# A change to a kernel

A Trainium2 kernel in Tile for eight cores. Each change is traced through the code before it is run; then its result is given, and at the end why.

## The inputs

From the reference program:

~~~python
kernel_name = 'mk_xattn_ffn_d1_seqx_r8_af38a8'
~~~

The reference program's inputs, by name, type and shape, before any split over the cores:

~~~text
x: bfloat16 [16, 256, 128]
ctx_1024: bfloat16 [16, 1601, 128]
L0_xattn_q_w: bfloat16 [128, 128]
L0_xattn_q_b: bfloat16 [128]
L0_xattn_k_w: bfloat16 [128, 128]
L0_xattn_k_b: bfloat16 [128]
L0_xattn_v_w: bfloat16 [128, 128]
L0_xattn_v_b: bfloat16 [128]
L0_xattn_o_w: bfloat16 [128, 128]
L0_xattn_o_b: bfloat16 [128]
L0_ffn_router_w: bfloat16 [8, 128]
L0_ffn_w1: bfloat16 [8, 128, 512]
L0_ffn_w2: bfloat16 [8, 512, 128]
~~~

## The kernel

This version passes the check below.

~~~python
import ml_dtypes
import numpy as np
from concourse import bass, mybir
from concourse.libnrt import CoreAddress, get_dma_mask_from_physical, logical_to_physical_core_id
F32 = mybir.dt.float32
BF = mybir.dt.bfloat16
I32 = mybir.dt.int32
AF = mybir.ActivationFunctionType
ALU = mybir.AluOpType
AX = mybir.AxisListType
ET = mybir.EngineType
NEG = -30000.0
SCALE = 8.0 ** -0.5
CAP = 1281.0
SAFE = 160.0
BIG = 3.0e38
def input_shard_spec():
    ax = ("core_a", "core_b", "hbm")
    return {"x": (ax, None, None), "ctx_1024": (ax, None, None)}
def _pack(cols):
    off, parts, n = {}, [], 0
    for k, a in cols.items():
        off[k] = (n, a.shape[1])
        n += a.shape[1]
        parts.append(a)
    return np.concatenate(parts, 1).astype(ml_dtypes.bfloat16), off
def _consts():
    p = np.arange(128)
    A, B = {}, {}
    pos = np.arange(256, dtype=np.float32)
    freq = 1.0 / 10000.0 ** (np.arange(4, dtype=np.float32) / 4)
    ang = pos[None, :] * freq[(p % 4)][:, None]
    sign = np.where(p % 8 < 4, -1.0, 1.0)[:, None]
    A["cos"] = np.cos(ang)
    A["sin"] = np.sin(ang) * sign
    A["hm"] = np.repeat((np.arange(4)[None, :] == ((p // 8) % 4)[:, None]).astype(float), 64, axis=1)
    A["hb"] = (np.arange(16)[None, :] == (p // 8)[:, None]).astype(float)
    m = np.zeros((128, 2, 2, 128))
    j = np.arange(128)
    for v in range(2):
        for hf in range(2):
            i = (32 * hf + p % 32)[:, None]
            ok = ((j < 64) & (j >= i) & (v == 0)) | ((j >= 64) & (j - 64 <= i))
            m[:, v, hf] = np.where(ok, 0.0, NEG)
    B["mask"] = m.reshape(128, 512)
    B["irep"] = (np.arange(32)[None, :] == (p % 32)[:, None]).astype(float)
    B["triu"] = (p[:, None] < p[None, :]).astype(float)
    B["ones"] = np.ones((128, 128))
    e = np.zeros((4, 32))
    for hh in range(4):
        e[hh, 8 * hh : 8 * hh + 8] = 1.0
    B["eo"] = np.broadcast_to(e.reshape(1, 128), (128, 128))
    mq = np.zeros((128, 2, 128))
    i = (p % 64)[:, None]
    for v in range(2):
        ok = ((j < 64) & (j >= i) & (v == 0)) | ((j >= 64) & (j - 64 <= i))
        mq[:, v] = np.where(ok, 0.0, NEG)
    B["irq"] = (np.arange(64)[None, :] == (p % 64)[:, None]).astype(float)
    B["mq"] = mq.reshape(128, 256)
    return _pack(A), _pack(B)
def kernel(tc, ins, outs):
    nc = tc.nc
    x, ctx = ins["x"], ins["ctx_1024"]
    out = outs[0]
    (caA, offA), (caB, offB) = _consts()
    tabA = nc.inline_tensor(caA, name="tabA")
    tabB = nc.inline_tensor(caB, name="tabB")
    rmask = np.zeros((8, 64), np.float32)
    for r in range(8):
        for q in range(8):
            rmask[r, q * 8 : q * 8 + 8] = 1.0 if q < r else 0.0
    rtab = nc.inline_tensor(rmask, name="rtab")
    groups = [list(range(8))]
    with (
        tc.sbuf_pool(name="sb", bufs=1) as sb,
        tc.psum_pool(name="pbig", bufs=1) as pbig,
        tc.psum_pool(name="psm", bufs=2) as psm,
        tc.manual_schedule(engines={ET.PE, ET.Activation, ET.DVE, ET.Pool}),
    ):
        V, P_, T = nc.vector, nc.gpsimd, nc.tensor
        nc.scalar.preload_act_table_set("natural_log_exp_and_others")
        xt = sb.tile([128, 2, 2, 128], BF, name="xt")
        ct = sb.tile([128, 2, 2, 128], BF, name="ct")
        cA = sb.tile([128, caA.shape[1]], BF, name="cA")
        cB = sb.tile([128, caB.shape[1]], BF, name="cB")
        wn = sb.tile([128, 4, 128], BF, name="wn")
        rwn = sb.tile([8, 128], BF, name="rwn")
        w1 = sb.tile([128, 8, 512], BF, name="w1")
        w2 = sb.tile([128, 8, 4, 128], BF, name="w2")
        rm = sb.tile([1, 8, 8], F32, name="rm")
        brow = sb.tile([128, 2, 2, 128], BF, name="brow")
        bv = sb.tile([128, 128], BF, name="bv")
        bo = sb.tile([128, 128], BF, name="bo")
        def C(k):
            if k in offA:
                a, n = offA[k]
                return cA[:, a : a + n]
            a, n = offB[k]
            return cB[:, a : a + n]
        def big(tag, shape, name):
            return pbig.tile(shape, F32, name=name, tag=tag)
        def sm(shape, name, dt=F32):
            return psm.tile(shape, dt, name=name, tag="sm")
        nc.sync.dma_start(out=xt[:], in_=x.rearrange("b (p j) d -> p b j d", j=2))
        nc.scalar.dma_start(out=ct[:], in_=ctx[:, 0:256, :].rearrange("b (p j) d -> p b j d", j=2))
        nc.sync.dma_start(out=wn[:, 1, :], in_=ins["L0_xattn_k_w"][:, :])
        nc.scalar.dma_start(out=wn[:, 0, :], in_=ins["L0_xattn_q_w"][:, :])
        nc.sync.dma_start(out=cA[:], in_=tabA[:, :])
        nc.sync.dma_start(out=wn[:, 2, :], in_=ins["L0_xattn_v_w"][:, :])
        nc.sync.dma_start(out=cB[:], in_=tabB[:, :])
        nc.sync.dma_start(out=wn[:, 3, :], in_=ins["L0_xattn_o_w"][:, :])
        w1d, w2d = ins["L0_ffn_w1"], ins["L0_ffn_w2"]
        for q in range(2):
            nc.sync.dma_start(out=w1[:, 4 * q : 4 * q + 4, :], in_=w1d[4 * q : 4 * q + 4].rearrange("e h f -> h e f"))
        for q in range(2):
            nc.sync.dma_start(
                out=w2[:, 4 * q : 4 * q + 4], in_=w2d[4 * q : 4 * q + 4].rearrange("e (p c) h -> p e c h", c=4)
            )
        pid = nc.sync.partition_id()
        nc.sync.dma_start(out=rm[:].rearrange("o a b -> o (a b)"), in_=rtab[bass.ds(pid, 1), :])
        idp = sb.tile([128, 256], BF, name="idp")
        ident = idp[:, 0:128]
        wz = sb.tile([128, 512], BF, name="wz")
        vx = sb.tile([128, 2, 4, 4, 160], BF, name="vx")
        ctxT = sb.tile([128, 2, 320], BF, name="ctxT")
        kT = sb.tile([128, 2, 320], BF, name="kT")
        epsc = sb.tile([128, 1], F32, name="epsc")
        alls = sb.tile([128, 8, 2, 256], BF, name="alls")
        lgp = sb.tile([128, 4, 16], F32, name="lgp")
        rep = sb.tile([128, 4, 8], F32, name="rep")
        onef = sb.tile([1, 128], F32, name="onef")
        onr = sb.tile([128, 256], BF, name="onr")
        mhalf = sb.tile([128, 2], F32, name="mhalf")
        ebase = sb.tile([128, 1], F32, name="ebase")
        U32 = mybir.dt.uint32
        V.memset(wz[:].bitcast(U32), 0)
        V.memset(brow[:].rearrange("o i v d -> o (i v d)").bitcast(U32), 0)
        V.memset(idp[:].bitcast(U32), 0)
        P_.memset(bv[:].bitcast(U32), 0)
        P_.memset(bo[:].bitcast(U32), 0)
        def row_load(k, dst):
            P_.dma_start(out=dst, in_=ins[f"L0_xattn_{k}_b"].rearrange("(o d) -> o d", o=1))
        row_load("k", brow[0:1, 1, 0, :])
        row_load("q", brow[0:1, 0, 0, :])
        P_.affine_select(
            out=ident, in_=ident, compare_op=ALU.not_equal, fill=1.0, base=0, pattern=[[-1, 128]], channel_multiplier=1
        )
        P_.affine_select(
            out=idp[:, 128:256].rearrange("p (a h e) -> p a h e", h=2, e=4),
            in_=idp[:, 128:256].rearrange("p (a h e) -> p a h e", h=2, e=4),
            compare_op=ALU.not_equal,
            fill=1.0,
            base=-4,
            pattern=[[-8, 16], [4, 2], [-1, 4]],
            channel_multiplier=1,
        )
        row_load("v", bv[0:1, :])
        row_load("o", bo[0:1, :])
        P_.dma_start(out=rwn[:], in_=ins["L0_ffn_router_w"][:, :])
        P_.memset(ebase[:], float(np.exp(SCALE)))
        P_.memset(lgp[:], BIG)
        P_.memset(rep[:], BIG)
        P_.memset(onef[:], 1.0)
        P_.memset(mhalf[:], -0.5)
        V.memset(epsc[:], 1e-5)
        V.memset(onr[:], 1.0)
        V.memset(ctxT[:, :, 0:64], 0.0)
        V.memset(kT[:, :, 0:64], 0.0)
        vz = vx[:, 0].rearrange("p b c d -> p (b c d)").bitcast(U32)
        V.memset(vz[:, 0:768], 0)
        nc.scalar.copy(
            vz[:, 768:1280].rearrange("p (a c) -> p a c", c=256),
            wz[:].bitcast(U32).unsqueeze(1).to_broadcast([128, 2, 256]),
        )
        wT = sb.tile([128, 2, 256], BF, name="wT")
        wvo = sb.tile([128, 2, 128], BF, name="wvo")
        xnT = sb.tile([128, 2, 256], BF, name="xnT")
        xn = sb.tile([128, 4, 128], BF, name="xn")
        st = sb.tile([128, 4, 6], F32, name="st")
        mv = sb.tile([128, 4, 2], F32, name="mv")
        rs = sb.tile([128, 4], F32, name="rs")
        qr = sb.tile([128, 2, 256], BF, name="qr")
        qx = sb.tile([128, 2, 4, 4, 64], BF, name="qx")
        sq = sb.tile([128, 2, 2, 256], BF, name="sq")
        ra = sb.tile([128, 2, 2, 2, 256], BF, name="ra")
        ke = sb.tile([128, 2, 256], BF, name="ke")
        hmv = C("hm").rearrange("p (h q) -> p h q", h=4)
        csv = cA[:, 0:512].rearrange("p (v s) -> p v s", v=2)
        def warm(dst, n=1):
            for _ in range(n):
                T.matmul(dst, wz[:, 0:128], wz[:], start=True, stop=True, skip_group_check=True)
        def tiles(b):
            return (2 * b, 2 * b + 1)
        def bsl(b):
            return slice(2 * b, 2 * b + 2)
        def ctx_T(b, cp):
            pc = sm([128, 2, 128], f"pc{b}", BF)
            for j in range(2):
                T.transpose(pc[:, j, :], ct[:, b, j, :], ident)
            cp(ctxT[:, b, 64:320].rearrange("d (p j) -> d j p", j=2), pc[:])
        def ln1_bn(b):
            for i in tiles(b):
                V.bn_stats(st[:, i, :], xt[:, b, i % 2, :])
        def ln1_aggr(b):
            for i in tiles(b):
                V.bn_aggr(mv[:, i, :], st[:, i, :])
        def ln1_rs(b):
            nc.scalar.activation(rs[:, bsl(b)], mv[:, bsl(b), 1], AF.Ln, bias=epsc[:], scale=1.0)
            nc.scalar.activation(rs[:, bsl(b)], rs[:, bsl(b)], AF.Exp, scale=-0.5)
        def ln1_apply(b, eng):
            for i in tiles(b):
                eng.tensor_scalar(
                    xn[:, i, :], xt[:, b, i % 2, :], mv[:, i, 0:1], rs[:, i : i + 1], ALU.subtract, ALU.mult
                )
        def x_T(b, cp):
            px = sm([128, 2, 128], f"px{b}", BF)
            for j in range(2):
                T.transpose(px[:, j, :], xn[:, 2 * b + j, :], ident)
            cp(xnT[:, b, :].rearrange("d (p j) -> d j p", j=2), px[:])
        def bias_mm(pq, i):
            for v in range(2):
                T.matmul(pq[:, v, :], brow[:, i, v, :], onr[:], start=(v == 0), stop=False, skip_group_check=True)
        def proj(pq, i, rhs):
            for v in range(2):
                T.matmul(
                    pq[:, v, :],
                    wT[:, i, 128 * v : 128 * v + 128],
                    rhs,
                    start=False,
                    stop=True,
                    skip_group_check=True,
                )
        def rope(eng, src, i, b, dst, cs):
            eng.tensor_tensor(ra[:, i, b, :, cs], src[:, :, cs], csv[:, :, cs], ALU.mult)
            eng.tensor_tensor(dst, ra[:, i, b, 0, cs], ra[:, i, b, 1, cs], ALU.add)
        def expand_q(b, t0, t1):
            n = t1 - t0
            src = qr[:, b, 64 * t0 : 64 * t1].rearrange("p (t q) -> p t q", q=64)
            V.tensor_tensor(
                qx[:, b, t0:t1],
                src.unsqueeze(2).to_broadcast([128, n, 4, 64]),
                hmv.unsqueeze(1).to_broadcast([128, n, 4, 64]),
                ALU.mult,
            )
        flag = sb.tile([1, 2], I32, name="flag")
        pns, oks = {}, {}
        def squares(b):
            V.tensor_tensor(sq[:, 0, b], kT[:, b, 64:320], kT[:, b, 64:320], ALU.mult)
            V.tensor_tensor(sq[:, 1, b], qr[:, b], qr[:, b], ALU.mult)
        def check_a(b):
            pn = pns[b] = sm([128, 512], f"pn{b}")
            for i in range(2):
                for j in range(2):
                    T.matmul(
                        pn[:, 16 * (2 * i + j) : 16 * (2 * i + j) + 16],
                        sq[:, i, b, 128 * j : 128 * j + 128],
                        C("hb"),
                        start=True,
                        stop=True,
                    )
        def check_b1(b):
            mx = oks[b, 0] = sb.tile([128, 1], F32, name=f"mx{b}")
            V.tensor_reduce(mx[:], pns[b][:, 0:64], axis=AX.X, op=ALU.max)
        def check_b2(b):
            ok = oks[b] = sb.tile([128, 1], BF, name=f"ok{b}")
            V.tensor_scalar(ok[:], oks[b, 0][:], SAFE, None, ALU.is_le)
        def check_c(b):
            T.matmul(pns[b][0:1, 256:257], oks[b][:], C("ones")[:, 0:1], start=True, stop=True)
            V.tensor_copy(flag[:, b : b + 1], pns[b][0:1, 256:257])
        def v_mm(b):
            pv = sm([128, 4, 4, 4, 8], f"pv{b}")
            T.matmul(
                pv[:].rearrange("k t g h d -> k t (g h d)"),
                onr[:, 0:128],
                bv[:].unsqueeze(1).to_broadcast([128, 4, 128]),
                start=True,
                stop=False,
                skip_group_check=True,
            )
            for t in range(4):
                T.matmul(
                    pv[:, t].rearrange("k g h d -> k (g h d)"),
                    ctxT[:, b, 64 * t : 64 * t + 128],
                    wvo[:, 0, :],
                    start=False,
                    stop=True,
                    skip_group_check=True,
                )
            return pv
        def v_evac(b, pv, cp):
            cp(
                vx[:, b].rearrange("k t g x -> k (t g) x").rearrange("k a (h x) -> k a h x", x=40)[:, :, :, 0:8],
                pv[:].rearrange("k t g h d -> k (t g) h d"),
            )
        maskv = C("mask").rearrange("p (v f k) -> p v f k", v=2, f=2)
        mqv = C("mq").rearrange("p (v k) -> p v k", v=2)
        irep, irq, eo = C("irep"), C("irq"), C("eo")
        Pt, Sd = {}, {}
        def mask_mm(b, tp, gp):
            S = Sd[b, tp, gp] = big("AB"[gp], [128, 2, 2, 4, 64], f"S{b}{tp}{gp}")
            for ti in range(2):
                for half in range(2):
                    v = 1 if (tp == 0 and ti == 0) else 0
                    for gi in range(2):
                        r = slice(32 * (2 * gp + gi), 32 * (2 * gp + gi) + 32)
                        T.matmul(
                            S[:, gi, ti, :, 32 * half : 32 * half + 32],
                            maskv[r, v, half, :],
                            irep[r, :].unsqueeze(1).to_broadcast([32, 4, 32]),
                            start=(half == 0 and ti == 0),
                            stop=False,
                            skip_group_check=True,
                        )
        def kq_mm(b, tp, gp):
            S = Sd[b, tp, gp]
            for ti in range(2):
                t = 2 * tp + ti
                for gi in range(2):
                    r = slice(32 * (2 * gp + gi), 32 * (2 * gp + gi) + 32)
                    T.matmul(
                        S[:, gi, ti],
                        kT[r, b, 64 * t : 64 * t + 128],
                        qx[r, b, t],
                        start=False,
                        stop=(ti == 1),
                        skip_group_check=True,
                    )
        def exps(b, tp, gp):
            P = Pt[b, tp, gp] = sb.tile([128, 2, 2, 4, 64], BF, name=f"P{b}{tp}{gp}")
            nc.scalar.activation(P[:], Sd[b, tp, gp][:], AF.Exp, scale=SCALE)
        def scores(b, tp, gp):
            mask_mm(b, tp, gp)
            kq_mm(b, tp, gp)
            exps(b, tp, gp)
        def mask_rows(S, tp, h):
            r = slice(64 * h, 64 * h + 64)
            for t0, t1, v in ((0, 1, 1), (1, 2, 0)) if tp == 0 else ((0, 2, 0),):
                T.matmul(
                    S[:, t0:t1],
                    mqv[r, v, :],
                    irq[r, :].unsqueeze(1).to_broadcast([64, 4 * (t1 - t0), 64]),
                    start=(t0 == 0),
                    stop=False,
                    skip_group_check=True,
                )
        def true_max(b):
            Q = sm([128, 2, 4, 64], "Q")
            for tp in range(2):
                for g in range(4):
                    r = slice(32 * g, 32 * g + 32)
                    mask_rows(Q[:], tp, g % 2)
                    for ti in range(2):
                        t = 2 * tp + ti
                        T.matmul(
                            Q[:, ti],
                            kT[r, b, 64 * t : 64 * t + 128],
                            qx[r, b, t],
                            start=False,
                            stop=(ti == 1),
                            skip_group_check=True,
                        )
                    m = sb.tile([128, 512], F32, name="fm", tag="fm")
                    D = sb.tile([128, 512], F32, name="fd", tag="fd")
                    V.tensor_copy(D[:], Q[:].rearrange("k t h q -> k (t h q)"))
                    P_.partition_all_reduce(m[:], D[:], 128, bass.bass_isa.ReduceOp.max)
                    V.tensor_tensor(D[:], D[:], m[:], ALU.subtract)
                    P_.tensor_tensor(
                        Pt[b, tp, g // 2][:, g % 2].rearrange("k t h q -> k (t h q)"),
                        ebase[:].to_broadcast([128, 512]),
                        D[:],
                        ALU.pow,
                    )
        def guard(b):
            (rv,) = nc.values_load_multi_w_load_instructions(
                flag[0:1, b : b + 1], engines=[ET.PE, ET.DVE, ET.Pool], min_val=0, max_val=128
            )[1]
            with tc.If(rv < 128, preferred_fallthrough_block=False):
                true_max(b)
        cn = sb.tile([128, 2, 256], BF, name="cn")
        cds = {}
        def pv_den(b, tp):
            cd = cds[b, tp] = big(f"C{tp}", [128, 2, 128], f"cd{b}{tp}")
            for hh in range(4):
                for g in range(4):
                    T.matmul(
                        cd[32 * g : 32 * g + 32, 1, :],
                        eo[:, 32 * hh : 32 * hh + 32],
                        Pt[b, tp, g // 2][:, g % 2, :, hh, :],
                        start=(hh == 0),
                        stop=False,
                        skip_group_check=True,
                    )
            for hh in range(4):
                for ti in range(2):
                    t = 2 * tp + ti
                    for g in range(4):
                        T.matmul(
                            cd[32 * g : 32 * g + 32, 0, 64 * ti : 64 * ti + 64],
                            vx[:, b, t, g, 32 * hh : 32 * hh + 32],
                            Pt[b, tp, g // 2][:, g % 2, ti, hh, :],
                            start=False,
                            stop=(hh == 3 and ti == 1),
                            skip_group_check=True,
                        )
        def norm(b, tp):
            cd = cds[b, tp]
            ts = slice(128 * tp, 128 * tp + 128)
            rd = sb.tile([128, 128], F32, name=f"rd{b}{tp}")
            V.reciprocal(rd[:], cd[:, 1, :])
            V.tensor_tensor(cn[:, b, ts], cd[:, 0, :], rd[:], ALU.mult)
        x1 = sb.tile([128, 4, 128], F32, name="x1")
        hb = sb.tile([128, 4, 128], BF, name="hb")
        hT = sb.tile([128, 2, 256], BF, name="hT")
        acc = sb.tile([128, 4, 128], F32, name="acc")
        st2 = sb.tile([128, 4, 6], F32, name="st2")
        mv2 = sb.tile([128, 4, 2], F32, name="mv2")
        ve = sb.tile([128, 4], F32, name="ve")
        rs2 = sb.tile([128, 4], F32, name="rs2")
        r1 = sb.tile([128, 4], F32, name="r1")
        m1 = sb.tile([128, 4], F32, name="m1")
        x1T = sb.tile([128, 2, 256], F32, name="x1T")
        rwT = sb.tile([128, 8], BF, name="rwT")
        rcT = sb.tile([128, 8], F32, name="rcT")
        m8 = sb.tile([128, 4, 8], F32, name="m8")
        mr = sb.tile([128, 4, 16], F32, name="mr")
        M = sb.tile([128, 4, 8], BF, name="M")
        sh = sb.tile([128, 4], F32, name="sh")
        Gp = sb.tile([128, 4, 8], F32, name="Gp")
        def cnj(b):
            return cn[:, b, :].rearrange("d (p j) -> d j p", j=2)
        rwp = {}
        def router_a():
            prw = rwp[0] = sm([128, 8], "prw")
            T.matmul(prw[:], rwn[:], ident[0:8, 0:8], start=True, stop=False, skip_group_check=True)
            nc.scalar.mul(rwT[:], prw[:], -1.0 / 128)
        def router_b():
            T.matmul(rwp[0][:], C("ones"), rwT[:], start=False, stop=True, skip_group_check=True)
            nc.scalar.copy(rcT[:], rwp[0][:])
        pops = {}
        def x1_pre(b):
            pp = pops[b] = sm([128, 2, 2, 128], f"po{b}")
            kw = dict(stop=False, skip_group_check=True)
            T.matmul(pp[:, 0], ident, xt[:, b], start=True, **kw)
            T.matmul(
                pp[:, 0], onr[:, 0:128], bo[:].unsqueeze(1).to_broadcast([128, 2, 128]), start=False, **kw
            )
            T.matmul(pp[:, 1], bo[:], onr[:], start=False, **kw)
            for j in range(2):
                T.matmul(pp[:, 1, j], xt[:, b, j, :], ident, start=False, **kw)
        def x1_mm(b):
            pp = pops[b]
            kw = dict(start=False, stop=True, skip_group_check=True)
            for j in range(2):
                T.matmul(pp[:, 0, j], cnj(b)[:, j, :], wvo[:, 1, :], **kw)
            T.matmul(pp[:, 1], wvo[:, 1, :], cnj(b), **kw)
        def x1_evac(b, cp):
            cp(x1[:, bsl(b)], pops[b][:, 0])
        def x1T_evac(b, cp):
            cp(x1T[:, b, :].rearrange("d (j p) -> d j p", j=2), pops[b][:, 1])
        def logit_mm(b):
            pl = sm([128, 2, 8], f"pl{b}")
            for j in range(2):
                T.matmul(pl[:, j, :], x1T[:, b, 128 * j : 128 * j + 128], rcT[:], start=True, stop=True)
            return pl
        def top_cp(b, pl):
            V.tensor_copy(lgp[:, bsl(b), 0:8], pl[:])
        def top_a(b):
            for i in tiles(b):
                V.max(m8[:, i, :], lgp[:, i, 0:8])
            V.tensor_copy(rep[:, bsl(b), 0:2], m8[:, bsl(b), 0:2])
        def top_b(b):
            for i in tiles(b):
                V.match_replace(
                    out=mr[:, i, :], in_to_replace=rep[:, i, :], in_values=lgp[:, i, :], imm_value=-BIG
                )
            V.tensor_scalar(M[:, bsl(b)], mr[:, bsl(b), 0:8], -BIG, 0.5, ALU.is_equal, ALU.mult)
        def ln2_stats(b):
            for i in tiles(b):
                V.bn_stats(st2[:, i, :], pops[b][:, 0, i % 2])
            for i in tiles(b):
                V.bn_aggr(mv2[:, i, :], st2[:, i, :])
        def ln2_rs(b):
            V.tensor_scalar(ve[:, bsl(b)], mv2[:, bsl(b), 1], 1e-5, None, ALU.add)
            P_.tensor_tensor(rs2[:, bsl(b)], ve[:, bsl(b)], mhalf[:], ALU.pow)
        def ln2_apply(b):
            for i in tiles(b):
                V.tensor_scalar(
                    hb[:, i, :], x1[:, i, :], mv2[:, i, 0:1], rs2[:, i : i + 1], ALU.subtract, ALU.mult
                )
        def h_T(b, cp):
            ph = sm([128, 2, 128], f"ph{b}", BF)
            for j in range(2):
                T.transpose(ph[:, j, :], hb[:, 2 * b + j, :], ident)
            cp(hT[:, b, :].rearrange("d (j p) -> d j p", j=2), ph[:])
        def acc_init(b):
            P_.tensor_scalar(r1[:, bsl(b)], rs2[:, bsl(b)], 1.0, None, ALU.add)
            P_.tensor_tensor(m1[:, bsl(b)], rs2[:, bsl(b)], mv2[:, bsl(b), 0], ALU.mult)
            for i in tiles(b):
                P_.tensor_scalar(
                    acc[:, i, :], x1[:, i, :], r1[:, i : i + 1], m1[:, i : i + 1], ALU.mult, ALU.subtract
                )
        def gate_a(b):
            P_.tensor_tensor(sh[:, bsl(b)], m8[:, bsl(b), 0], m8[:, bsl(b), 1], ALU.add)
            P_.tensor_scalar(sh[:, bsl(b)], sh[:, bsl(b)], 0.5, None, ALU.mult)
            for i in tiles(b):
                P_.tensor_scalar(
                    Gp[:, i, :], lgp[:, i, 0:8], sh[:, i : i + 1], rs2[:, i : i + 1], ALU.subtract, ALU.mult
                )
        def gate_b(b):
            nc.scalar.activation(Gp[:, bsl(b)], Gp[:, bsl(b)], AF.Tanh)
        def gate_c(b):
            V.scalar_tensor_tensor(Gp[:, bsl(b)], Gp[:, bsl(b)], 1.0, M[:, bsl(b)], ALU.add, ALU.mult)
        w1v = w1[:].rearrange("h e (p c) -> h e c p", c=4)
        fin = sb.tile([128, 4, 128], BF, name="fin")
        G = sb.tile([128, 4, 8], F32, name="G")
        hids = {}
        def mm1(b, e):
            k = (8 * b + e) % 3
            hid = hids[b, e] = sb.tile([128, 4, 256], BF, name="hid", tag="hid", bufs=16)
            if k < 2:
                parts = [(big("AB"[k], [128, 4, 256], "H"), 0, 4)]
            else:
                parts = [(big(f"C{i}", [128, 2, 256], "Hc"), 2 * i, 2 * i + 2) for i in range(2)]
            for H, c0, c1 in parts:
                for c in range(c0, c1):
                    T.matmul(H[:, c - c0, :], w1v[:, e, c, :], hT[:, b, :], start=True, stop=True)
                nc.scalar.activation(hid[:, c0:c1], H[:], AF.Silu)
        def mm2(b, e, js, O=None):
            hid = hids[b, e]
            if O is None:
                O = sm([128, len(js), 128], "O")
            for n, j in enumerate(js):
                for c in range(4):
                    T.matmul(
                        O[:, n, :], hid[:, c, 128 * j : 128 * j + 128], w2[:, e, c, :], start=(c == 0), stop=(c == 3)
                    )
            for n, j in enumerate(js):
                i = 2 * b + j
                dst = fin if e == 7 else acc
                V.scalar_tensor_tensor(
                    dst[:, i, :], O[:, n, :], G[:, i, e : e + 1], acc[:, i, :], ALU.mult, ALU.add
                )
        lo, hi, al = slice(0, 128), slice(128, 256), slice(0, 256)
        sc = nc.scalar.copy
        vc = V.tensor_copy
        wvp = big("A", [128, 256], "wvp")
        wzp = big("B", [128, 512], "wzp")
        wkp = big("C0", [128, 256], "wkp")
        wqp = big("C1", [128, 256], "wqp")
        warm(wzp[:], 5)
        ln1_bn(0)
        ln1_aggr(0)
        ln1_bn(1)
        ln1_aggr(1)
        ctx_T(0, vc)
        ln1_rs(0)
        ln1_rs(1)
        T.matmul(wkp[:], wn[:, 1, :], idp[:], start=True, stop=True)
        sc(wT[:, 1, :], wkp[:])
        T.matmul(wqp[:], wn[:, 0, :], idp[:], start=True, stop=True)
        sc(wT[:, 0, :], wqp[:])
        ctx_T(1, sc)
        warm(wzp[:], 1)
        pk0 = big("B", [128, 2, 256], "pk0")
        bp = brow[:].rearrange("o i v (a h d) -> o i v a h d", h=2, d=4)
        for h in range(2):
            vc(bp[0:1, :, 1, :, h, :], bp[0:1, :, 0, :, 1 - h, :])
        ln1_apply(0, V)
        bias_mm(pk0, 1)
        proj(pk0, 1, ctxT[:, 0, 64:320])
        x_T(0, sc)
        ln1_apply(1, P_)
        pq0 = big("C0", [128, 2, 256], "pq0")
        bias_mm(pq0, 0)
        proj(pq0, 0, xnT[:, 0, :])
        for i in range(2):
            T.matmul(wvp[:, 128 * i : 128 * i + 128], wn[:, 2 + i, :], ident, start=True, stop=True)
        sc(wvo[:].rearrange("p a b -> p (a b)"), wvp[:])
        rope(V, pk0, 1, 0, kT[:, 0, 64:192], lo)
        rope(V, pq0, 0, 0, qr[:, 0, lo], lo)
        expand_q(0, 0, 2)
        pk1 = sm([128, 2, 256], "pk1")
        bias_mm(pk1, 1)
        proj(pk1, 1, ctxT[:, 1, 64:320])
        sc(ke[:], pk1[:])
        x_T(1, sc)
        mask_mm(0, 0, 0)
        pv0 = v_mm(0)
        v_evac(0, pv0, sc)
        kq_mm(0, 0, 0)
        exps(0, 0, 0)
        rope(V, pk0, 1, 0, kT[:, 0, 192:320], hi)
        rope(V, pq0, 0, 0, qr[:, 0, hi], hi)
        scores(0, 0, 1)
        pq1 = big("C1", [128, 2, 256], "pq1")
        bias_mm(pq1, 0)
        proj(pq1, 0, xnT[:, 1, :])
        wz2 = sm([128, 512], "wz2")
        warm(wz2[:], 2)
        expand_q(0, 2, 4)
        squares(0)
        rope(P_, ke[:], 1, 1, kT[:, 1, 64:320], al)
        P_.memset(vx[:, 1].rearrange("p b c d -> p (b c d)").bitcast(U32), 0)
        check_a(0)
        scores(0, 1, 0)
        V.tensor_tensor(ra[:, 0, 1], pq1[:], csv, ALU.mult)
        check_b1(0)
        V.tensor_tensor(qr[:, 1, :], ra[:, 0, 1, 0], ra[:, 0, 1, 1], ALU.add)
        check_b2(0)
        expand_q(1, 0, 4)
        scores(0, 1, 1)
        check_c(0)
        pv1 = v_mm(1)
        v_evac(1, pv1, sc)
        scores(1, 0, 0)
        guard(0)
        squares(1)
        check_a(1)
        check_b1(1)
        check_b2(1)
        scores(1, 0, 1)
        check_c(1)
        wz6 = big("C1", [128, 512], "wz6")
        warm(wz6[:], 3)
        scores(1, 1, 0)
        pv_den(0, 0)
        scores(1, 1, 1)
        pv_den(0, 1)
        x1_pre(0)
        guard(1)
        norm(0, 0)
        norm(0, 1)
        router_a()
        nc.scalar.preload_act_table_set("silu_and_others")
        x1_mm(0)
        ln2_stats(0)
        ln2_rs(0)
        pv_den(1, 0)
        router_b()
        x1T_evac(0, sc)
        x1_evac(0, sc)
        pv_den(1, 1)
        norm(1, 0)
        pl0 = logit_mm(0)
        norm(1, 1)
        x1_pre(1)
        wz5 = big("A", [128, 512], "wz5")
        warm(wz5[:], 2)
        ln2_apply(0)
        x1_mm(1)
        h_T(0, sc)
        acc_init(0)
        top_cp(0, pl0)
        top_a(0)
        mm1(0, 0)
        top_b(0)
        gate_a(0)
        x1T_evac(1, vc)
        pl1 = logit_mm(1)
        mm1(0, 1)
        ln2_stats(1)
        ln2_rs(1)
        top_cp(1, pl1)
        top_a(1)
        top_b(1)
        x1_evac(1, sc)
        mm1(0, 2)
        gate_b(0)
        pcnt = sm([1, 8], "pcnt")
        for i in range(4):
            T.matmul(pcnt[:], C("ones")[:, 0:1], M[:, i, :], start=(i == 0), stop=(i == 3))
        mine = sb.tile([1, 8], F32, name="mine")
        V.tensor_copy(mine[:], pcnt[:])
        every = sb.tile([1, 8, 8], F32, name="every")
        ev = sb.tile([1, 8, 8], F32, name="ev")
        offs = sb.tile([1, 8], F32, name="offs")
        mm1(0, 3)
        with tc.collective(replica_groups=groups, shared_outs=[every[:]], sems=1) as cc:
            (recv,) = cc.sems
            n = cc.remote_dma_broadcast_einops(every[:], mine[:], remote_sem=recv, repeat="R p f -> S p R f")
            ln2_apply(1)
            h_T(1, vc)
            gate_a(1)
            pr = sm([128, 4, 8], "pr")
            for b in range(2):
                for j in range(2):
                    i = 2 * b + j
                    terms = [(C("triu"), M[:, 2 * b, :]), (C("triu"), M[:, 2 * b + 1, :])]
                    if j == 1:
                        terms.append((ident, M[:, 2 * b, :]))
                    if b == 1:
                        terms += [(C("ones"), M[:, 0, :]), (C("ones"), M[:, 1, :])]
                    for k, (l, r) in enumerate(terms):
                        T.matmul(pr[:, i, :], l, r, start=(i == 0 and k == 0), stop=False, skip_group_check=True)
            gate_b(1)
            mm1(0, 4)
            cc.wait_inc(recv, n, acquire=[every[:]])
        acc_init(1)
        P_.memset(alls[:].rearrange("p a b c -> p (a b c)").bitcast(U32), 0)
        V.tensor_tensor(ev[:], every[:], rm[:], ALU.mult)
        V.tensor_reduce(offs[:], ev[:].rearrange("o r e -> o e r"), axis=AX.X, op=ALU.add)
        T.matmul(
            pr[:], onef[:], offs[:].unsqueeze(1).to_broadcast([1, 4, 8]), start=False, stop=True, skip_group_check=True
        )
        gate_c(0)
        gate_c(1)
        V.scalar_tensor_tensor(G[:], pr[:], 0.5 * CAP, Gp[:], ALU.is_lt, ALU.mult)
        mm1(0, 5)
        mm1(0, 6)
        mm1(0, 7)
        for e in range(8):
            mm1(1, e)
            mm2(0, e, (0, 1))
        for e in range(8):
            O = sm([128, 2, 128], "O") if e % 4 < 2 else big(f"C{e % 2}", [128, 2, 128], "O")
            mm2(1, e, (0, 1), O)
        pieces = (("b0", slice(1, 8)), ("b1", slice(1, 4)), ("b1", slice(4, 8)))
        finv = fin[:].rearrange("p i d -> p (i d)")
        def region(piece, t, r):
            if piece == "b0":
                return (t[:, r, 0], finv[:, 0:256])
            return (t[:, r, 1], finv[:, 256:512])
        with tc.collective(replica_groups=groups, shared_outs=[alls[:]], sems=3) as cc:
            for stage in ((0,), (1, 2)):
                for arm in tc.SwitchCoreId([ET.Pool], n=128):
                    lg0 = arm.logical - arm.logical % 8
                    rank = arm.logical % 8
                    t_phys = logical_to_physical_core_id(lg0)
                    if rank == 0:
                        if stage[0] == 0:
                            cc.wait_entry_barrier(synchronizes=[])
                        for k in stage:
                            piece, rr = pieces[k]
                            tot = 0
                            for r in range(rr.start, rr.stop):
                                m = get_dma_mask_from_physical(logical_to_physical_core_id(lg0 + r), t_phys)
                                tot += bin(m).count("1")
                            cc.wait_inc(cc.sems[k], tot, acquire=[region(piece, alls, rr)[0]])
                    else:
                        t = CoreAddress.from_physical(t_phys)
                        for k in stage:
                            piece, rr = pieces[k]
                            if rr.start <= rank < rr.stop:
                                dst, src = region(piece, alls, rank)
                                cc.remote_dma(
                                    dst,
                                    src,
                                    remote_sem=cc.sems[k],
                                    pid=t.pnc,
                                    routing_id=t.rid,
                                    dma_engine_mask=get_dma_mask_from_physical(arm.pa.phys, t_phys),
                                )
        ov = out.rearrange("(r b) (p j) d -> b p r (j d)", b=2, j=2)
        nc.sync.dma_start(out=ov[0, :, 1:8], in_=alls[:, 1:8, 0])
        for b in range(2):
            nc.scalar.dma_start(
                out=out[b].rearrange("(p j) d -> p j d", j=2), in_=fin[:, 2 * b : 2 * b + 2, :]
            )
        nc.sync.dma_start(out=ov[1, :, 1:4], in_=alls[:, 1:4, 1])
        nc.sync.dma_start(out=ov[1, :, 4:8], in_=alls[:, 4:8, 1])
~~~

## The check

Each version is built for the chip and then run in the instruction-level simulator with its race detector on. The run must end, and the outputs must be finite and agree with the reference within bounds. A version can fail by a data race, a semaphore race, a deadlock, NaN or inf, wrong values, a read of memory that it has not written, or a refusal by the build. The simulator fills memory that was never written with NaN and refuses most reads of bytes that still belong to an earlier tile. Tile gives a tile its slot at its first write; tiles of one tag take their slots in the order in which the code first writes them, while other ready work may be reordered; a deadlock over slots is found when the kernel is built.

## Change 1, to the kernel above

~~~diff
--- before.py
+++ after.py
@@ -12,7 +12,7 @@
 NEG = -30000.0
 SCALE = 8.0 ** -0.5
 CAP = 1281.0
-SAFE = 160.0
+SAFE = 110.0
 BIG = 3.0e38
 def input_shard_spec():
     ax = ("core_a", "core_b", "hbm")
@@ -402,12 +402,17 @@
                             stop=(hh == 3 and ti == 1),
                             skip_group_check=True,
                         )
+        rds = {}
+        def recip(b, tp, act):
+            rd = rds[b, tp] = sb.tile([128, 128], F32, name=f"rd{b}{tp}")
+            if act:
+                nc.scalar.activation(rd[:], cds[b, tp][:, 1, :], AF.Ln)
+                nc.scalar.activation(rd[:], rd[:], AF.Exp, scale=-1.0)
+            else:
+                V.reciprocal(rd[:], cds[b, tp][:, 1, :])
         def norm(b, tp):
-            cd = cds[b, tp]
             ts = slice(128 * tp, 128 * tp + 128)
-            rd = sb.tile([128, 128], F32, name=f"rd{b}{tp}")
-            V.reciprocal(rd[:], cd[:, 1, :])
-            V.tensor_tensor(cn[:, b, ts], cd[:, 0, :], rd[:], ALU.mult)
+            V.tensor_tensor(cn[:, b, ts], cds[b, tp][:, 0, :], rds[b, tp][:], ALU.mult)
         x1 = sb.tile([128, 4, 128], F32, name="x1")
         hb = sb.tile([128, 4, 128], BF, name="hb")
         hT = sb.tile([128, 2, 256], BF, name="hT")
@@ -432,10 +437,10 @@
         def router_a():
             prw = rwp[0] = sm([128, 8], "prw")
             T.matmul(prw[:], rwn[:], ident[0:8, 0:8], start=True, stop=False, skip_group_check=True)
-            nc.scalar.mul(rwT[:], prw[:], -1.0 / 128)
+            V.tensor_scalar(rwT[:], prw[:], -1.0 / 128, None, ALU.mult)
         def router_b():
             T.matmul(rwp[0][:], C("ones"), rwT[:], start=False, stop=True, skip_group_check=True)
-            nc.scalar.copy(rcT[:], rwp[0][:])
+            V.tensor_copy(rcT[:], rwp[0][:])
         pops = {}
         def x1_pre(b):
             pp = pops[b] = sm([128, 2, 2, 128], f"po{b}")
@@ -458,7 +463,7 @@
         def x1T_evac(b, cp):
             cp(x1T[:, b, :].rearrange("d (j p) -> d j p", j=2), pops[b][:, 1])
         def logit_mm(b):
-            pl = sm([128, 2, 8], f"pl{b}")
+            pl = big(f"C{b}", [128, 2, 8], f"pl{b}")
             for j in range(2):
                 T.matmul(pl[:, j, :], x1T[:, b, 128 * j : 128 * j + 128], rcT[:], start=True, stop=True)
             return pl
@@ -622,33 +627,37 @@
         check_c(1)
         wz6 = big("C1", [128, 512], "wz6")
         warm(wz6[:], 3)
+        router_a()
         scores(1, 1, 0)
+        scores(1, 1, 1)
+        router_b()
         pv_den(0, 0)
-        scores(1, 1, 1)
+        recip(0, 0, False)
         pv_den(0, 1)
+        recip(0, 1, True)
         x1_pre(0)
         guard(1)
         norm(0, 0)
         norm(0, 1)
-        router_a()
-        nc.scalar.preload_act_table_set("silu_and_others")
         x1_mm(0)
         ln2_stats(0)
         ln2_rs(0)
         pv_den(1, 0)
-        router_b()
+        recip(1, 0, True)
         x1T_evac(0, sc)
         x1_evac(0, sc)
         pv_den(1, 1)
         norm(1, 0)
+        recip(1, 1, True)
+        nc.scalar.preload_act_table_set("silu_and_others")
         pl0 = logit_mm(0)
-        norm(1, 1)
         x1_pre(1)
         wz5 = big("A", [128, 512], "wz5")
         warm(wz5[:], 2)
         ln2_apply(0)
+        norm(1, 1)
+        h_T(0, vc)
         x1_mm(1)
-        h_T(0, sc)
         acc_init(0)
         top_cp(0, pl0)
         top_a(0)
~~~

### Trace

1. Inventory, in diff order.
- `SAFE` goes from 160 to 110; it feeds `check_b2` and so the flag that `guard` reads.
- `recip` is new: it writes SBUF `rd{b}{tp}` on VectorE, or on ScalarE as Ln then Exp(-x); `norm` keeps only the multiply.
- `router_a` and `router_b` evacuate PSUM on VectorE instead of ScalarE.
- `logit_mm` takes tag `C0` or `C1` instead of `sm`.
- `router_a`/`router_b` move before `pv_den(0, 0)`, which now follows `scores(1, 1, 1)`.
- `recip` calls are inserted; the silu table preload moves after `recip(1, 1, True)`; `norm(1, 1)` moves after `ln2_apply(0)`; `h_T(0, vc)` moves before `x1_mm(1)`.

2. `SAFE` and the range of Ln. `check_a` sums 8 squares per head through `hb`; a flag of 128 means every squared norm of q and k is at most 110. By Cauchy-Schwarz |q·k| ≤ 110, so the exponent is at most 110·0.3536 = 38.9. One term lies between about 1.3e-17 and 7.8e-17·1e33 = 7.8e16. That last product is better written directly: e^38.9 is about 7.8e16. A column sums at most 128 keys, so the denominator stays below about 1.0e19. The old 160 allowed e^56.6, near 4e24. The new denominators are positive normal fp32 numbers, and the smaller `SAFE` narrows their range. The Trainium skill does not say where the Ln table saturates.

3. The other branch: does a taken `guard` give Ln a zero? `true_max` subtracts the partition maximum and raises `ebase` to a value ≤ 0, so each column holds a term of 1 and the denominator lies in [1, 128]. `guard(0)` stands before `pv_den(0, 0)`, and `guard(1)` before `pv_den(1, 0)`, so each `recip` sees the rewritten `Pt`. No zero or infinity reaches Ln.

4. Are the bytes of `cd[:, 1, :]` complete when ScalarE reads? The `hh` loop in `pv_den` writes `cd[32 * g : 32 * g + 32, 1, :]` for g = 0..3, all 128 partitions and 128 columns, with `start=(hh == 0)`. In each quadrant the next `start=False` matmuls to column block 0 find cleared bits and overwrite, then add. Tile makes the reader wait for the writes in that bank. ScalarE may read fp32 PSUM and write fp32 SBUF, so the operands are legal.

5. Is `rd` written before its read, under its key? `recip(0,0)`, `(0,1)`, `(1,0)`, `(1,1)` each precede `norm` of the same pair. The names are distinct, as for the four live `P{b}{tp}{gp}` tiles in this one-buffer pool. The in-place Exp depends on the Ln through the tracked tile. `norm(0, 1)` on VectorE waits for ScalarE's Exp through `rds`. All four pairs are covered.

6. ScalarE tables. The queue is kept in written order by `manual_schedule`: exps of (1,1,0) and (1,1,1), Ln/Exp for (0,1), Ln/Exp for (1,0), two copies, Ln/Exp for (1,1), then `preload_act_table_set("silu_and_others")`. The first Silu is in `mm1(0, 0)` and Tanh in `gate_b(0)`. The set `natural_log_exp_and_others` holds both exp and ln, so the moved preload leaves the right set active for each call.

7. Router on VectorE. `rwn` is loaded early by the Pool DMA and `ident` is made early. `prw` is [128,8], started with `start=True, stop=False`; VectorE reads the partial sum into `rwT`, and `router_b` adds `ones @ rwT` with `start=False`. Does anything in between clear those bits? Only `scores(1, 1, 0)` and `scores(1, 1, 1)` issue there, in tags A and B, which are other banks. The read of a partial sum is synchronised, which the Trainium skill's PSUM page allows. `rcT` is then written before `logit_mm(0)`.

8. Slots of tag `sm`, two banks. The order is now pn0, pv1, Q (guard 0), pn1, prw, po0, Q (guard 1), po1, ph0, pcnt, ph1, pr, O.
- prw takes the slot not held by pn1; pv1's evacuation and guard 0's readers come earlier.
- po0 takes pn1's slot after `V.tensor_copy(flag[:, b : b + 1]...)`, which precedes it in the code and depends only on earlier matmuls.
- Q in guard 1 takes prw's slot, released by `V.tensor_copy(rcT[:], rwp[0][:])`, already ahead of the guard.
- po1 takes the slot of Q or prw while po0 is open.
- ph0 needs po0's slot: the last readers are `ln2_stats(0)`, `x1T_evac(0, sc)` and `x1_evac(0, sc)`, all ahead of `h_T(0, vc)`.
- pcnt takes ph0's slot after the VectorE copy. ph1 takes po1's, whose readers `x1T_evac(1, vc)`, `ln2_stats(1)`, `x1_evac(1, sc)` are ahead. pr takes pcnt's after the `mine` copy.
Every release is ahead of its claimant.

9. Slots of C0 and C1. C0 runs pq0, cd00, cd10, pl0, Hc; C1 runs pq1, wz6, cd01, cd11, pl1, Hc. cd10 waits for `norm(0, 0)`; cd11 waits for `norm(0, 1)`, hence for `recip(0, 1, True)`. pl0 waits for `norm(1, 0)`, written before it. pl1 waits for `norm(1, 1)`, before `x1_mm(1)`. `mm1(0, 2)` waits for `top_cp(0)` and `top_cp(1)`, both written earlier. Size: [128,2,8] fp32 is 64 bytes, within the 2 KiB bank.

10. Could the queues form a cycle? TensorE runs x1_mm(0), pv_den(1,0), pv_den(1,1), pl0, x1_pre(1), warm, ph0, x1_mm(1). VectorE runs norm(0,0), norm(0,1), ln2_stats(0), norm(1,0), ln2_apply(0), norm(1,1), ph0 copy. ScalarE runs recip(0,1), recip(1,0), the two po0 copies, recip(1,1).
- norm(1,0) needs recip(1,0), which needs pv_den(1,0): all earlier.
- ph0 needs ln2_apply(0), which needs the ScalarE copy of x1 and Pool's `rs2`; neither waits for ph0.
- norm(1,1) needs recip(1,1), which needs pv_den(1,1), before pl0.
- x1_mm(1) needs norm(1,1), which needs nothing from ph0.
The order is acyclic. ScalarE is not a branch engine in `guard`, and its recip runs outside the If.

11. `h_T(0)` between the opening of po1 and `x1_mm(1)`: do its transposes clear po1's bits? ph0 occupies the other `sm` bank, and the zero region is one bank. The partial sum in po1 survives.

12. Concurrent readers. ScalarE's Ln and VectorE's multiply read one cd bank, but the multiply needs `rd`, produced after the Ln, so they cannot coincide. po0 is read by VectorE and ScalarE as one tile, which Tile serialises per bank.

13. Weighing. No step leaves an open fault. The riskiest new access is Ln over the denominators in step 2; `SAFE = 110.0` bounds them below about 1e19, and the `true_max` path bounds them to [1, 128]. The riskiest slot claim, Q in guard 1, is closed by the `rcT` copy. The residue is Ln/Exp accuracy at large arguments and the guard branch being taken more often. The forecast is that the version passes.

Verdict before the run: it passes the check (chance of passing: 86 in 100).

### Result

The version passed the check.

## Why change 1 passed

A near version deadlocked:

~~~text
concourse.bass_interp.DeadlockException: Deadlock detected!
Tile Q_677 (needed by I-676, BassTileConditionalBlock from kernel.py::377) is waiting for a slot of tag 'sm' of pool 'psm' (bufs=2); all of that tag's slots are held by po0_658, prw_552.
If the tiles on a line above must be live at the same time, raise bufs= for their tag or give some of them another tag.
Core 0, ins I-754, InstTensorTensor from kernel.py::415 deadlocked waiting for instruction I-676, BassTileConditionalBlock from kernel.py::377 to start in instruction I-754
[cut]
~~~

From that version to this one:

~~~diff
--- before.py
+++ after.py
@@ -464,5 +464,5 @@
             cp(x1T[:, b, :].rearrange("d (j p) -> d j p", j=2), pops[b][:, 1])
         def logit_mm(b):
-            pl = sm([128, 2, 8], f"pl{b}")
+            pl = big(f"C{b}", [128, 2, 8], f"pl{b}")
             for j in range(2):
                 T.matmul(pl[:, j, :], x1T[:, b, 128 * j : 128 * j + 128], rcT[:], start=True, stop=True)
@@ -628,7 +628,8 @@
         wz6 = big("C1", [128, 512], "wz6")
         warm(wz6[:], 3)
+        router_a()
         scores(1, 1, 0)
         scores(1, 1, 1)
-        router_a()
+        router_b()
         pv_den(0, 0)
         recip(0, 0, False)
@@ -639,5 +640,4 @@
         norm(0, 0)
         norm(0, 1)
-        router_b()
         x1_mm(0)
         ln2_stats(0)
~~~

Tag `sm` has two slots, and `guard(1)` needs one for `Q` in `true_max`, since the build must place that tile whether or not the branch is taken. `x1_pre(0)` holds the other slot with `po0`, whose readers come after the guard. In the version that passes, `router_a()` stands before `scores(1, 1, 0)` and `router_b()` before `pv_den(0, 0)`, so the last reader of `prw`, `V.tensor_copy(rcT[:], rwp[0][:])`, precedes the guard and frees its slot.

In the near version `router_a()` preceded the guard but `router_b()` followed `norm(0, 1)`. Its message says so: `Q_677` waits while `po0_658` and `prw_552` hold every slot. The `InstTensorTensor` I-754, likely the multiply in `norm`, waits for block I-676. In the original kernel `router_a()` came after `guard(1)`, so `prw` held nothing there.

The other hunk matters too: with `pl0` in `sm`, `ph0` would wait for `top_cp(0, pl0)`, which comes after the copy of `h_T(0, vc)` on VectorE. `big(f"C{b}", ...)` removes that second cycle. That hunk alone was not run. The rule, that a tile's slot is free only after its last use, here a read, fits the message and the code.

The trace in hindsight. Step 8 decided it: it listed the `sm` tiles in order and gave `Q` the slot of `prw`, freed by the copy to `rcT`. Step 9 checked the C0 and C1 slots.

Step 5 is false where it says "the four live `P{b}{tp}{gp}` tiles": the name runs over two values of b, tp and gp, so there are eight; the check of the four `rd` tiles is unaffected.

The pass settles, for the simulator and these inputs, the open doubt about Ln and Exp accuracy in step 13. Ln saturation on the chip was left open and stays so, not run.

To carry over. When a PSUM tile's allocation is moved ahead of a conditional that takes a tile of the same tag, check that its last reader also comes before the conditional, counting the other tiles still open against `bufs`.
